# A change to a kernel

A Trainium2 kernel in raw Bass. Each change is traced through the code before it is run; then its result is given, and at the end why.

## The inputs

The reference program's inputs, by name, type and shape:

~~~text
L0_attn_x: float32 [1, 2048, 128]
L0_attn_wq: float32 [128, 128]
L0_attn_w_down: float32 [128, 64]
L0_attn_wk_up: float32 [64, 128]
L0_attn_wv_up: float32 [64, 128]
L0_attn_wo: float32 [128, 128]
L0_ffn_in_proj_w: float32 [384, 128]
L0_ffn_in_proj_b: float32 [384]
L0_ffn_out_proj_w: float32 [128, 128]
L0_ffn_out_proj_b: float32 [128]
L0_ffn_ln1_g: float32 [128]
L0_ffn_ln1_b: float32 [128]
L0_ffn_ln2_g: float32 [128]
L0_ffn_ln2_b: float32 [128]
L0_ffn_wg: float32 [128, 8]
L0_ffn_w1: float32 [8, 128, 512]
L0_ffn_b1: float32 [8, 512]
L0_ffn_w2: float32 [8, 512, 128]
L0_ffn_b2: float32 [8, 128]
~~~

## The kernel

This version passes the check below. Parts that the changes do not touch are left out, as marked.

~~~python
from contextlib import ExitStack
import numpy as np
import concourse.bass as bass
from concourse import mybir
from concourse.alu_op_type import AluOpType as ALU
ACT = mybir.ActivationFunctionType
AX = mybir.AxisListType.X
F32 = mybir.dt.float32
BF16 = mybir.dt.bfloat16
I32 = mybir.dt.int32
P = 128
D = 128
S = 2048
T = S // P
G = 4
GT = T // G
GW = GT * P
# ... lines 18 to 21 left out
H = 16
HD = D // H
NG = 4
GH = H // NG
# ... lines 26 to 28 left out
SCALE = float(HD) ** -0.5
SAFE = 40.0
MASKED = -1e30
Q_PIECE = (2, 0, 0, 0, 1, 1)
K_PIECE = (0, 1, 0, 2, 0, 1)
HALF = P // 2
PAIRS = H // 2
SHIFT_ROW = len(Q_PIECE) * HD
MASK_ROW = SHIFT_ROW + 3
PER_TILE = P // PAGE
USED = MASK_ROW + GT * (PER_TILE - 1)
VW = HD + 1
# ... lines 41 to 55 left out
FIRST_UNIT = [min(n for n, unit in enumerate(UNITS) if unit[1] == m) for m in range(len(GROUPS))]
LAST_UNIT = [max(n for n, unit in enumerate(UNITS) if unit[1] == m) for m in range(len(GROUPS))]
LAST_GROUP = [max(m for m, group in enumerate(GROUPS) if group[0] == k) for k in range(len(BLOCKS))]
SLOTS = 3
# ... lines 60 to 71 left out
EARLY_BANK = {step: 7 - GROUPS[m][0] % OB for m, step in EARLY_AT}
EXP_AFTER = {LAST_UNIT[m] + AHEAD + 1: i for m, (step, i) in EARLY_AT if step == "L"}
# ... lines 74 to 84 stand in the diff
    {
        "pe": "O3 A3 P3 C3 L3 R3 K3 B3 E12 E13 E14 E15",
        "act": "A3 M3 C3 L3 K3 B3 E12 E13 E14 E15",
# ... lines 88 to 93 left out
def build(nc, a, out):
    with ExitStack() as ctx:
        def sb(name, shape, dt=F32):
            return ctx.enter_context(nc.sbuf_tensor(name, shape, dt))
        def sem(name):
            return ctx.enter_context(nc.semaphore(name))
        ps = ctx.enter_context(nc.psum_tensor("ps", [P, 8, 512], F32))
        ident = sb("ident", [P, P])
# ... lines 102 to 104 left out
        neg_half = sb("neg_half", [P, GT])
# ... lines 106 to 111 left out
        w12 = sb("w12", [P, E * D])
        b12_big = sb("b12_big", [TE, GT, D])
# ... lines 114 to 120 stand in the diff
        xT = trio[:, 0:S]
        sin = trio[:, S:2 * S]
        cos = trio[:, 2 * S:3 * S]
# ... lines 124 to 126 left out
        rstd = sb("rstd", [P, T])
        neg_mean = sb("neg_mean", [P, T])
        offset = sb("offset", [P, T])
# ... lines 130 to 134 left out
        pick = sb("pick", [P, T, E])
        coefT = sb("coefT", [TE, G, P])
# ... lines 137 to 144 stand in the diff
            ((arena[:, 10240:11264], trio[:, 2 * S:2 * S + 1024]), (arena[:, 12288:13312], trio[:, 2 * S + 1024:3 * S])))
# ... lines 146 to 160 stand in the diff
        b1_t = fold[:, 12288:12320].rearrange("p (c e) -> p c e", c=FC)
        b12_cols = fold[:, 12320:12320 + TE].rearrange("p (t e) -> p t e", e=E)
# ... lines 163 to 168 left out
        v_st = sb("v_st", [P, T, H, VW])
        o_t = sb("o_t", [P, GW // VC, VC])
        attn_n = sb("attn_n", [P, GW // VC, VC])
        den = sb("den", [P, GW // VC])
# ... lines 173 to 182 stand in the diff
        topT = sb("topT", [GH * T, P])
        piece_dram = nc.dram_tensor("piece_dram", [2, len(Q_PIECE), HD, 2, PAIRS, S], BF16).ap()
        shift_dram = nc.dram_tensor("shift_dram", [H, S], F32).ap()
# ... lines 186 to 189 left out
        packed_in = [sem(f"packed_in{c}") for c in range(G)]
        wo_in = sem("wo_in")
        const_in, mha_in, route_in, fold_in, att_in, rope_in, template_in = (sem(n) for n in
            ("const_in", "mha_in", "route_in", "fold_in", "att_in", "rope_in", "template_in"))
        prep_pool, prep_dve, prep_act, prep_mm = (sem(n) for n in ("prep_pool", "prep_dve", "prep_act", "prep_mm"))
        ln_part, ln_stats, ln_var, ln_rstd, ln_offset, normed = ([sem(f"{n}_{kind}") for kind in ("rows", "ln1", "ln2", "attn")]
            for n in ("ln_part", "ln_stats", "ln_var", "ln_rstd", "ln_offset", "normed"))
        turned, copied = ([sem(f"{n}_{kind}") for kind in ("rows", "y1", "out", "attn")] for n in ("turned", "copied"))
        mha_mm, mha_read, logit_mm = sem("mha_mm"), sem("mha_read"), sem("logit_mm")
        max_ready, kept, high_mm, low_mm = (sem(n) for n in ("max_ready", "kept", "high_mm", "low_mm"))
        route, logit_sub, exp_ready, pick_ready, place_mm, coef_ready, coef_mm, coefT_ready = (sem(n) for n in
            ("route", "logit_sub", "exp_ready", "pick_ready", "place_mm", "coef_ready", "coef_mm", "coefT_ready"))
        xb_ready, bias_mm, bias_read = (sem(n) for n in ("xb_ready", "bias_mm", "bias_read"))
        high_ready, pair_ready, quad_ready, z_ready = (sem(n) for n in
# ... lines 204 to 216 stand in the diff
        out_mm, stored = sem("out_mm"), sem("stored")
        block = ctx.enter_context(nc.Block())
        ROWS, LN1, LN2, ATTN = range(4)
        Y1, OUT = 1, 2
        CHAIN, BIAS, MISC = 4, 6, 7
        def cols(g):
            return slice(GW * g, GW * (g + 1))
        def bank_tiles(b):
            return ps[:, b, :].rearrange("p (t d) -> p t d", d=D)
        def rows_of(v, n=GT):
            return v.unsqueeze(1).to_broadcast([P, n, D])
        def group(g):
            return slice(GT * g, GT * (g + 1))
        def by_head(w):
            return w.rearrange("p (pair two d) -> p d two pair", two=2, d=HD)
        def by_half(w):
# ... lines 233 to 246 stand in the diff
                sp.dma_start(x_tm[:, group(g), :],
                             a["x"][cols(g), :].rearrange("(t p) d -> p t d", p=P)).then_inc(x_in[g], 16)
# ... lines 249 to 254 left out
            for dst, src in ((g1c[:], a["g1c"]), (wg[:], a["wg"]), (tri_bf[:], a["tri"].bitcast(BF16)),
                             (rank[:], a["rank"].partition_broadcast(P))):
                sp.dma_start(dst, src).then_inc(route_in, 16)
# ... lines 258 to 264 stand in the diff
                sp.dma_start(w2[:, e, :, :], a["w2"][e].rearrange("(p c) d -> p c d", c=FC)).then_inc(w_in[e], 16)
            for dst, src in ((wqo[:, 0, :], a["wq"]), (wdu[:, 0, :], a["w_downT"]),
                             (wdu[:, 1, :], a["wk_up"]), (wdu[:, 2, :], a["wv_up"])):
                sp.dma_start(dst, src).then_inc(att_in, 16)
            for h in range(GH):
                sp.dma_start(wqo[VC * h:VC * (h + 1), 1, :],
                             a["wo"].rearrange("(g h d) n -> h g d n", g=NG, h=GH)[h]).then_inc(wo_in, 16)
            for i, dst in enumerate((cos, sin)):
# ... lines 273 to 282 stand in the diff
                        src = piece_dram[side, :, :, half, from_pairs, where].rearrange("b d p n -> (b d) p n")
                        sp.dma_start(packed[HALF * half:HALF * half + SHIFT_ROW, side, pairs, where], src).then_inc(done, 16)
# ... lines 285 to 316 stand in the diff
                    sp.dma_start(packed[at:at + 1, 0, 0:GH // 2, :], none).then_inc(max_in, 16)
                sp.sem_inc(top_out, 16)
                with sp.Fori(0, NG) as g:
# ... lines 320 to 322 left out
                    dst = shift_dram[bass.ds(g * GH, GH), :].rearrange("h (t p) -> (h t) p", p=P)
# ... lines 324 to 345 left out
        def _(pool):
# ... lines 347 to 362 left out
            def add_experts(n, t):
# ... lines 364 to 368 left out
                pool.tensor_tensor(q, pair[n][:, t % 2, 0:2 * D], pair[n][:, t % 2, 2 * D:4 * D],
                                   ALU.add).then_inc(quad_ready, 1)
                pool.wait_ge(quad_ready, 2 * k + 1)
                pool.tensor_tensor(q[:, 0:D], q[:, 0:D], q[:, D:2 * D], ALU.add).then_inc(quad_ready, 1)
# ... lines 373 to 379 stand in the diff
                    ins = pool.tensor_scalar(y[:, t, :], y[:, t, :], rstd[:, t:t + 1], offset[:, t:t + 1], ALU.mult, ALU.add)
                ins.then_inc(normed[kind], 1)
            pool.memset(neg_half[:], -0.5).then_inc(prep_pool, 1)
            pool.wait_ge(prep_pool, 1)
            def feed_forward(n):
                for step, g in steps(n, "pool"):
# ... lines 386 to 399 left out
                    elif step == "E":
# ... lines 401 to 407 stand in the diff
                ln_rsqrt(LN1, 1, g)
                normalise(LN1, 1, g)
# ... lines 410 to 420 left out
        def _(act):
            def normalise(kind, n, g, src, dst):
                act.wait_ge(ln_offset[kind], 2 * (normed_groups(kind) * n + g) + 2)
                for t in range(GT * g, GT * (g + 1)):
                    ins = nc.scalar.activation(dst[:, t, :], src[:, t, :], ACT.Identity,
                                               bias=offset[:, t:t + 1], scale=rstd[:, t:t + 1])
                ins.then_inc(normed[kind], 1)
            def copy_turned(kind, n, g, bank, dst):
                act.wait_ge(turned[kind], G * n + g + 1)
                nc.scalar.activation(dst[:, cols(g)], ps[:, bank, :], ACT.Copy).then_inc(copied[kind], 1)
# ... lines 431 to 433 left out
            def feed_forward(n):
                for step, g in steps(n, "act"):
# ... lines 436 to 440 left out
                    elif step == "C":
                        act.wait_ge(route_in, 16 * ROUTE)
                        act.wait_ge(turned[Y1], q + 1)
                        nc.scalar.activation(y1T[n][:, cols(g)], ps[:, bank, :], ACT.Identity,
                                             bias=g1c[:, 1:2], scale=g1c[:, 0:1]).then_inc(copied[Y1], 1)
                    elif step == "L":
                        gate_exp(n, g)
                    elif step == "D":
                        act.wait_ge(prep_mm, 4 + g)
                        nc.scalar.activation(w12[:, 512 * g:512 * (g + 1)], ps[:, g, :], ACT.Copy).then_inc(prep_act, 1)
                    elif step == "K":
                        act.wait_ge(coef_mm, q + 1)
                        nc.scalar.activation(coefT[:, g, :], ps[0:TE, MISC, P * (2 + g % 2):P * (3 + g % 2)],
# ... lines 454 to 460 stand in the diff
                        act.wait_ge(coef_ready, G * n + t // GT + 1)
                        if t >= 2:
                            act.wait_ge(pair_ready, k - 1)
                        for e in range(E // 2, E):
                            cut = slice(D * (e - E // 2), D * (e - E // 2 + 1))
                            ins = nc.scalar.activation(prod[n][:, t % 2, cut], ps[:, t % 2, cut], ACT.Copy,
                                                       scale=coef[n][:, t, e:e + 1])
                        ins.then_inc(high_ready, 1)
# ... lines 469 to 495 stand in the diff
                    act.wait_ge(pv_done, UNITS[n - PB][1] + 1)
                at = 2 * (n % SLOTS)
                nc.scalar.activation(pexp[:, n % PB, :], ps[:, at:at + 2, :].rearrange("p b n -> p (b n)"), ACT.Exp,
                                     scale=SCALE).then_inc(exp_done, 1)
# ... lines 500 to 503 left out
        def _(dve):
# ... lines 505 to 580 left out
            def feed_forward(n):
                for step, g in steps(n, "dve"):
# ... lines 583 to 603 left out
                    elif step == "D":
                        dve.wait_ge(fold_in, 16 * FOLD)
                        dve.wait_ge(prep_mm, 6)
                        dve.tensor_tensor(b12_cols, ps[:, 2, 0:E].unsqueeze(1).to_broadcast([P, GT, E]),
                                          b2_t.unsqueeze(1).to_broadcast([P, GT, E]), ALU.add).then_inc(prep_dve, 1)
                    elif step == "H":
                        dve.wait_ge(prep_mm, 7)
                        dve.wait_ge(const_in, 16 * SMALL)
# ... lines 612 to 623 stand in the diff
                            dve.tensor_tensor(y[:, tt, :], y[:, tt, :], rows_of(lnb[:, 0, :]), ALU.mult).then_inc(z_part, 1)
                            dve.wait_ge(z_part, q + 1)
                            dve.wait_ge(xb_ready, q + 1)
                            dve.tensor_tensor(x_tm[:, tt, :], y[:, tt, :], xb[n][:, tt, :], ALU.add).then_inc(x_new[0], 1)
                        else:
# ... lines 629 to 636 left out
                            for t in range(GT * g, GT * (g + 1)):
                                ins = dve.scalar_tensor_tensor(x_tm[:, t, :], y[:, t, :], rstd[:, t:t + 1], xb[n][:, t, :],
                                                               ALU.mult, ALU.add)
                            ins.then_inc(x_new[2 * n], 1)
                        if n == 0:
# ... lines 642 to 706 stand in the diff
                dve.memset(top[:, GH * T:P], 0.0).then_inc(max_read, 2)
# ... lines 708 to 719 left out
                dve.wait_ge(true_shift, 1)
                dve.tensor_tensor(shift_rest, shift, shift3[:, 0, :], ALU.subtract).then_inc(true_shift, 1)
                dve.wait_ge(true_shift, 2)
                dve.tensor_copy(shift3[:, 1, :], shift_rest).then_inc(true_shift, 1)
# ... lines 724 to 730 stand in the diff
                if k:
# ... lines 732 to 738 left out
                dve.tensor_tensor(attn_n[:, :, HD * g:HD * (g + 1)], o_t[:, :, 0:HD],
                                  den[:].unsqueeze(2).to_broadcast([P, GW // VC, HD]), ALU.mult).then_inc(o_read, 1)
                if g == NG - 1:
                    dve.wait_ge(o_read, k + 1)
                    dve.transpose(oT[:, cols(c)], attn_n[:].rearrange("p t v -> p (t v)")).then_inc(copied[OUT], 1)
            def early(step, i):
                bank, q, k = EARLY_BANK[step, i], G + i, T + i
                if step == "O":
                    if i == 0:
                        dve.wait_ge(piece_out, 16 * 2 * STORE_DMAS * G)
                    add_attention(i, bank)
                    row_stats(1, i)
                elif step == "A":
                    dve.wait_ge(turned[ROWS], q + 1)
                    dve.tensor_copy(xT[:, cols(i)], ps[:, bank, :]).then_inc(copied[ROWS], 1)
# ... lines 754 to 763 left out
                elif step == "K":
                    dve.wait_ge(coef_mm, q + 1)
# ... lines 766 to 772 stand in the diff
                        dve.wait_ge(pair_ready, k - 1)
                    for e in range(E // 2, E):
                        cut = slice(D * (e - E // 2), D * (e - E // 2 + 1))
# ... lines 776 to 792 left out
        def _(pe):
            def by_tile(bank, g, lhs, rhs, done):
                for k in range(GT):
                    n = P * (GT * g + k)
                    ins = pe.matmul(ps[:, bank, D * k:D * (k + 1)], lhs[:, n:n + P], rhs, start=True, stop=True)
                ins.then_inc(done, 1)
# ... lines 799 to 805 left out
            def turn_rows(kind, g, src, bank):
                for k in range(GT):
                    ins = pe.transpose(ps[:, bank, P * k:P * (k + 1)], src[:, GT * g + k, :], ident[:])
                ins.then_inc(turned[kind], 1)
# ... lines 810 to 852 left out
            def feed_forward(n):
                for step, g in steps(n, "pe"):
# ... lines 855 to 912 left out
                    elif step == "E":
# ... lines 914 to 917 left out
                        if t >= 2:
                            pe.wait_ge(high_ready, k - 1)
                        experts(n, t, 1, t % 2)
                        if t >= 2:
# ... lines 922 to 958 stand in the diff
                pe.sem_inc(top_mm, 1)
                with pe.Fori(0, NG) as gg:
                    pe.wait_ge(max_in, gg * (16 * PACK_DMAS) + 16 * (SHIFT_DMAS + PACK_DMAS))
                    pe.wait_ge(top_ready, gg + 1)
                    for m in range(GH * T):
                        h, t = m // T, m % T
                        pe.wait_ge(max_read, gg * (GH * T) + m + 1)
                        rows = slice(HALF * (h % 2), HALF * (h % 2) + SHIFT_ROW)
# ... lines 967 to 978 left out
                    pe.transpose(ps[:, 0, 0:P], top[:], ident[:]).then_inc(top_mm, 1)
                pe.wait_ge(top_ready, 1 + NG)
                pe.wait_ge(shift_out, 16 * 2)
            def scores(n):
# ... lines 983 to 989 stand in the diff
                    for b in range(2):
                        h, j, q, w, col = banks[b][i]
                        rows = slice(HALF * b, HALF * b + (USED if j >= GT * c else MASK_ROW))
# ... lines 993 to 1021 left out
            def early(at, step, i):
# ... lines 1023 to 1042 left out
                    turn_coef(1, i, bank)
                elif step == "B":
# ... lines 1045 to 1051 stand in the diff
                while done < min(LAST_UNIT[m] + AHEAD, len(UNITS)):
                    scores(done)
                    done += 1
# ... lines 1055 to 1060 left out
PREP_MM, PREP_DVE = 8, 7
def bf16_bits(x):
    return (x.astype(np.float32).view(np.uint32) >> 16).astype(np.uint16)
def constants():
    inv = 1.0 / 10000.0 ** (np.arange(0, HD, 2, dtype=np.float32) / HD)
    ang = np.outer(np.arange(S, dtype=np.float32), inv)
# ... lines 1067 to 1072 stand in the diff
    k_side[0:3] = 1
    for i in range(GT):
        for r in range(1, PER_TILE):
            at = MASK_ROW - SHIFT_ROW + i * (PER_TILE - 1) + r - 1
            q_side[at] = (tile == i) & (page < r)
            k_side[at] = np.where((tile == i) & (page == r), MASKED, 0.0)
    return {
        "ident": np.eye(P, dtype=np.float32),
        "centre": (np.eye(P) - 1.0 / D).astype(np.float32),
        "tri": bf16_bits(np.stack([np.triu(np.ones((P, P))), np.ones((P, P))], axis=1)),
        "tile_is": (te[:TE, None] // E == np.arange(GT)[None, :]).astype(np.float32),
# ... lines 1084 to 1089 stand in the diff
    import concourse.bacc as _bacc
    from concourse.bass_utils import run_bass_kernel_spmd as _run
    v = {k: np.asarray(x) for k, x in inputs.items()}
# ... lines 1093 to 1112 left out
~~~

## The check

Each version is built for the chip and then run in the instruction-level simulator with its race detector on. The run must end, and the outputs must be finite and agree with the reference within bounds. A version can fail by a data race, a semaphore race, a deadlock, NaN or inf, wrong values, a read of memory that it has not written, or a refusal by the build. The simulator fills memory that was never written with NaN and refuses most reads of bytes that still belong to an earlier tile.

## Change 1, to the kernel above

~~~diff
--- before.py
+++ after.py
@@ -74,11 +74,14 @@
 ORDER = (
     {
         "pe": "A0 W0 A1 P0 P1 D0 C0 D1 D2 L0 A2 C1 P2 R0 A3 D3 P3 K0 D4 L1 D5 D6 D7 R1 H0 K1 C2 C3 B0 E0 E1 L2 "
-              "E2 E3 B1 R2 E4 E5 K2 E6 E7 L3 B2 E8 E9 R3 E10 E11 K3 E12 E13 B3 E14 T0 E15 T1 T2 T3",
+              "E2 E3 B1 R2 E4 E5 K2 E6 E7 L3 B2 E8 E9 R3 E10 E11 K3 E12 E13 B3 E14 T0 E15 J0 J1 Q0 Q1 T1 J2 N0 J3 V0 "
+              "N1 Q2 T2 Q3 J4 N2 J5 V1 N3 Q4 T3 Q5 J6 N4 J7 V2 N5 Q6 Q7 N6 V3 N7",
         "act": "A0 A1 M0 M1 C0 L0 A2 C1 A3 D0 K0 M2 L1 M3 D1 K1 C2 C3 B0 E0 E1 E2 L2 E3 B1 E4 E5 K2 V0 E6 E7 L3 "
-               "B2 S0 E8 E9 E10 E11 K3 E12 V1 E13 B3 E14 T0 E15 V2 S1 T1 S2 T2 S3 T3",
+               "B2 S0 E8 E9 E10 E11 K3 E12 V1 E13 B3 E14 T0 E15 V2 S1 G0 G1 T1 I0 S2 I1 Y0 U0 T2 G2 G3 I2 S3 I3 Y1 U1 "
+               "T3 G4 G5 I4 I5 Y2 U2 G6 G7 I6 I7 Y3 U3",
         "dve": "X0 X1 W0 X2 P0 P1 X3 L0 R0 P2 K0 P3 L1 R1 D0 K1 H0 E0 E1 L2 E2 R2 E3 K2 Z0 E4 E5 F0 L3 E6 E7 R3 "
-               "E8 E9 K3 Z1 E10 E11 E12 F1 E13 Z2 E14 E15 F2 Z3 F3",
+               "E8 E9 K3 Z1 E10 E11 E12 F1 E13 Z2 E14 E15 J0 J1 F2 I0 I1 Z3 Y0 J2 Y1 U0 J3 U1 F3 I2 I3 J4 Y2 Y3 U2 "
+               "J5 U3 I4 J6 I5 Y4 J7 Y5 U4 U5 I6 I7 Y6 Y7 U6 U7",
         "pool": "X0 X1 X2 P0 P1 X3 D0 B0 B1 B2 B3 P2 P3 E0 E1 E2 E3 Z0 E4 E5 F0 E6 E7 E8 E9 Z1 E10 E11 E12 E13 Z2 "
                 "F1 E14 E15 F2 Z3 F3",
     },
@@ -114,7 +117,7 @@
         wqo = sb("wqo", [P, 2, D])
         wdu = sb("wdu", [64, 3, D])
         wkv = sb("wkv", [P, 2, D])
-        wsw = sb("wsw", [P, 2, D])
+        swap = sb("swap", [P, P])
         wq = sb("wq", [P, D])
         x_tm = sb("x_tm", [P, T, D])
         trio = sb("trio", [P, 3 * S])
@@ -137,8 +140,8 @@
         arena = sb("arena", [P, 14336])
         def rows(k):
             return arena[:, S * k:S * (k + 1)].rearrange("p (t d) -> p t d", d=D)
-        xn, y = rows(0), rows(1)
-        base = rows(2), arena[:, 4096:5120].rearrange("p (t d) -> p t d", d=D)
+        xn, y = arena[:, 0:1024].rearrange("p (t d) -> p t d", d=D), rows(1)
+        base = arena[:, 4096:5120].rearrange("p (t d) -> p t d", d=D)
         xb = rows(3), rows(0)
         y1T = arena[:, 4 * S:5 * S], trio[:, S:2 * S]
         prod, pair = ([v.rearrange("p (b n) -> p b n", b=2) for v in both] for both in
@@ -146,15 +149,17 @@
         quad = [arena[:, at:at + 512].rearrange("p (b n) -> p b n", b=2) for at in (13312, 5120)]
         logit, expo, coef, ranked = ([arena[:, at + P * k:at + P * (k + 1)].rearrange("p (t e) -> p t e", e=E)
                                       for at in (13824, 5632)] for k in range(4))
-        piece = arena[:, 0:6144].bitcast(BF16).rearrange("p (s k n) -> p s k n", s=2, k=3)
         pexp = arena[:, 6144:14336].rearrange("p (b n) -> p b n", b=PB)
-        rope = arena[:, 6144:10240].rearrange("p (b k n) -> p b k n", b=2, k=4)
-        square = arena[:, 10240:12288].bitcast(BF16).rearrange("p (w n) -> p w n", w=2 * G)
+        rope = [arena[:, at:at + 1024].rearrange("p (k n) -> p k n", k=2) for at in (1024, 5120)]
+        rest = arena[:, 11264:12288].rearrange("p (b n) -> p b n", b=2)
         shift = arena[0:H, 9216:11264]
         shift_rest = arena[0:H, 11264:13312]
         shift3 = arena[0:H, 6144:9216].bitcast(BF16).rearrange("h (k n) -> h k n", k=3)
         oT = trio[:, 0:S]
         packed = sb("packed", [P, 2, PAIRS, S], BF16)
+        spare = [packed[:, i // PAIRS, i % PAIRS, GW * (G - 1):S] for i in range(14)]
+        piece = [spare[3 * i:3 * i + 3] for i in range(4)]
+        square = spare[12:14]
         fold = packed[:].rearrange("p b h n -> p (b h n)").bitcast(F32)
         w1T = fold[:, 0:4096].rearrange("p (e c d) -> p e c d", e=E, c=FC)
         w2 = fold[:, 4096:8192].rearrange("p (e c d) -> p e c d", e=E, c=FC)
@@ -173,10 +178,9 @@
         head_of = sb("head_of", [P, H], BF16)
         longest = sb("longest", [H, 2, G])
         bound_k = sb("bound_k", [H, G + 1])
-        bound_qk = sb("bound_qk", [H, G])
-        worst = sb("worst", [H, G + 1])
+        bound_q = sb("bound_q", [H, 1])
         line = sb("line", [H, G])
-        beyond = sb("beyond", [H, 2])
+        within = sb("within", [H, 1])
         shift_row = sb("shift_row", [H, S], BF16)
         flag = sb("flag", [1, 1], I32)
         top = sb("top", [P, P])
@@ -204,13 +208,13 @@
             ("high_ready", "pair_ready", "quad_ready", "z_ready"))
         z_part = sem("z_part")
         x_new = [sem(f"x_new_{after}") for after in ("ffn0", "attn", "ffn1")]
-        proj_mm, rope_part, rotated, high_piece, rest_ready, mid_piece, low_piece = (sem(n) for n in
-            ("proj_mm", "rope_part", "rotated", "high_piece", "rest_ready", "mid_piece", "low_piece"))
-        v_mm, v_ready, v_ones, piece_out, o_clear = (sem(n) for n in ("v_mm", "v_ready", "v_ones", "piece_out", "o_clear"))
+        proj_mm, rope_part, rot_mm, high_piece, rest_ready, mid_piece, low_piece = (sem(n) for n in
+            ("proj_mm", "rope_part", "rot_mm", "high_piece", "rest_ready", "mid_piece", "low_piece"))
+        v_mm, v_ready, v_ones, piece_out = (sem(n) for n in ("v_mm", "v_ready", "v_ones", "piece_out"))
         max_in, max_mm, max_read, top_mm, top_ready, top_out = (sem(n) for n in
             ("max_in", "max_mm", "max_read", "top_mm", "top_ready", "top_out"))
-        squared, norm_mm, bound, beyond_mm, flag_ready, true_shift = (sem(n) for n in
-            ("squared", "norm_mm", "bound", "beyond_mm", "flag_ready", "true_shift"))
+        squared, norm_mm, bound, row_ready, within_mm, flag_ready, true_shift = (sem(n) for n in
+            ("squared", "norm_mm", "bound", "row_ready", "within_mm", "flag_ready", "true_shift"))
         row_out, shift_in, shift3_out, shift_out = (sem(n) for n in ("row_out", "shift_in", "shift3_out", "shift_out"))
         score_mm, exp_done, pv_done = sem("score_mm"), sem("exp_done"), sem("pv_done")
         o_turned, den_ready, o_read = (sem(n) for n in ("o_turned", "den_ready", "o_read"))
@@ -233,14 +237,18 @@
             return w.rearrange("p (d two pair) -> p d two pair", two=2, d=HD)
         def normed_groups(kind):
             return {ROWS: 0, LN2: G - 1}.get(kind, G)
-        def base_rows(n, g):
-            return base[n][:, GT * (g % 2):GT * (g % 2 + 1), :] if n else base[0][:, group(g), :]
-        def base_tile(n, t):
-            return base[n][:, t % (2 * GT) if n else t, :]
-        SMALL, MHA, ROUTE, FOLD = 3, 6, 4, 2
+        def chunk_of_two(v, g):
+            return v[:, GT * (g % 2):GT * (g % 2 + 1), :]
+        SMALL, MHA, ROUTE, FOLD = 4, 6, 4, 2
         PACK_DMAS, SHIFT_DMAS = 4, 2
         STORE_DMAS = len(set(Q_PIECE))
-        BOUNDS, BOUND_NORMS, BOUND_SHIFT = 7, 2, 5
+        BOUNDS, BOUND_LINE = 4, 3
+        TEMPLATE_DMAS = 4
+        ONE, TWO = 4, 5
+        def packed_dmas(g):
+            return PACK_DMAS + SHIFT_DMAS + (TEMPLATE_DMAS if g == G - 1 else 0)
+        def pair_of(w):
+            return (0, 2, 6)[w % 3]
         @block.sync
         def _(sp):
             def load_x(g):
@@ -258,7 +266,7 @@
             sp.dma_start(b1_t, a["b1_t"]).then_inc(fold_in, 16)
             sp.dma_start(b2_t, a["b2_t"]).then_inc(fold_in, 16)
             for dst, src in ((lnb[:], a["lnb"].partition_broadcast(P)), (tile_is[:], a["tile_is"]),
-                             (head_of[:], a["head_of"].bitcast(BF16))):
+                             (head_of[:], a["head_of"].bitcast(BF16)), (swap[:], a["swap"])):
                 sp.dma_start(dst, src).then_inc(const_in, 16)
             for e in range(E):
                 sp.dma_start(w1T[:, e, :, :], a["w1T"][e].rearrange("(p c) d -> p c d", c=FC)).then_inc(w_in[e], 16)
@@ -273,10 +281,13 @@
                 sp.dma_start(dst, a["rope"][i]).then_inc(rope_in, 16)
             sp.wait_ge(prep_mm, PREP_MM)
             sp.wait_ge(prep_dve, PREP_DVE)
-            for side in range(2):
-                for half in range(2):
-                    src = a["template"][side].bitcast(BF16).unsqueeze(1).to_broadcast([USED - SHIFT_ROW, PAIRS, S])
-                    sp.dma_start(packed[HALF * half + SHIFT_ROW:HALF * half + USED, side, :, :], src).then_inc(template_in, 16)
+            def load_template(where, done):
+                n = len(range(S)[where])
+                for side in range(2):
+                    for half in range(2):
+                        src = a["template"][side].bitcast(BF16)[:, where].unsqueeze(1).to_broadcast([USED - SHIFT_ROW, PAIRS, n])
+                        sp.dma_start(packed[HALF * half + SHIFT_ROW:HALF * half + USED, side, :, where], src).then_inc(done, 16)
+            load_template(slice(0, GW * (G - 1)), template_in)
             def load_packed(from_pairs, pairs, where, done):
                 for side in range(2):
                     for half in range(2):
@@ -285,32 +296,39 @@
             def load_shift_row(g):
                 sp.wait_ge(row_out, 16 * (g + 1))
                 if g == 0:
-                    sp.wait_ge(template_in, 16 * 2 * 2)
+                    sp.wait_ge(template_in, 16 * TEMPLATE_DMAS)
+                if g == G - 1:
+                    sp.wait_ge(packed_in[g], 16 * (PACK_DMAS + TEMPLATE_DMAS))
                 for half in range(2):
                     at = HALF * half + SHIFT_ROW
                     sp.dma_start(packed[at:at + 1, 0, :, cols(g)],
                                  row_dram[PAIRS * half:PAIRS * (half + 1), cols(g)].unsqueeze(0)).then_inc(packed_in[g], 16)
             for g in range(G):
-                for side, pieces in enumerate((Q_PIECE, K_PIECE)):
-                    sp.wait_ge(low_piece, 2 * g + side + 1)
+                for side, pieces in ((1, K_PIECE), (0, Q_PIECE)):
+                    w = 2 * g + 1 - side
+                    sp.wait_ge(low_piece, w + 1)
                     for k in range(3):
                         at = [b for b, of in enumerate(pieces) if of == k]
                         step = at[1] - at[0] if len(at) > 1 else 1
                         dst = piece_dram[side, at[0]:at[-1] + 1:step, :, :, :, cols(g)].rearrange("b d two p n -> (d two p) b n")
-                        src = piece[:, side, k, cols(g)].unsqueeze(1).to_broadcast([P, len(at), GW])
+                        src = piece[w % 4][k].unsqueeze(1).to_broadcast([P, len(at), GW])
                         sp.dma_start(dst, src).then_inc(piece_out, 16)
                 sp.wait_ge(piece_out, 16 * 2 * STORE_DMAS * (g + 1))
+                if g == G - 1:
+                    sp.wait_ge(norm_mm, 2 * G)
                 load_packed(slice(0, PAIRS), slice(0, PAIRS), cols(g), packed_in[g])
+                if g == G - 1:
+                    load_template(cols(g), packed_in[g])
                 if g >= 1:
                     load_shift_row(g - 1)
-                sp.wait_ge(bound, BOUNDS * g + BOUND_SHIFT)
+                sp.wait_ge(row_ready, g + 1)
                 sp.dma_start(row_dram[:, cols(g)], shift_row[:, cols(g)]).then_inc(row_out, 16)
             load_shift_row(G - 1)
             sp.wait_ge(flag_ready, 1)
             beyond_safe = sp.value_load(flag[0:1, 0:1], min_val=0, max_val=H)
             with sp.If(beyond_safe > 0):
                 for g in range(G):
-                    sp.wait_ge(packed_in[g], 16 * (PACK_DMAS + SHIFT_DMAS))
+                    sp.wait_ge(packed_in[g], 16 * packed_dmas(g))
                 for half in range(2):
                     at = HALF * half + SHIFT_ROW
                     none = a["template"][0, 0:1].bitcast(BF16).unsqueeze(1).to_broadcast([1, GH // 2, S])
@@ -373,7 +391,7 @@
                 pool.wait_ge(quad_ready, 2 * k + 2)
                 if t % GT == 0:
                     pool.wait_ge(bias_read, G * n + t // GT + 1)
-                pool.tensor_tensor(y[:, t, :], q[:, 0:D], base_tile(n, t), ALU.add).then_inc(z_ready, 1)
+                pool.tensor_tensor(y[:, t, :], q[:, 0:D], base[:, t % (2 * GT), :], ALU.add).then_inc(z_ready, 1)
             def normalise(kind, n, g):
                 pool.wait_ge(ln_offset[kind], 2 * (normed_groups(kind) * n + g) + 2)
                 for t in range(GT * g, GT * (g + 1)):
@@ -401,7 +419,7 @@
                         add_experts(n, g)
             feed_forward(0)
             pool.memset(v_st[:, :, :, HD:VW], 1.0).then_inc(v_ones, 1)
-            pool.wait_ge(piece_out, 16 * 2 * STORE_DMAS * G)
+            pool.wait_ge(rot_mm, 2 * G)
             for g in range(EARLY):
                 ln_rsqrt(ROWS, 1, g)
                 add_bias(1, g)
@@ -454,7 +472,9 @@
                                              ACT.Copy).then_inc(coefT_ready, 1)
                     elif step == "B":
                         act.wait_ge(bias_mm, q + 1)
-                        nc.scalar.activation(base_rows(n, g), bank_tiles(BIAS), ACT.Copy).then_inc(bias_read, 1)
+                        if n == 0 and g >= 2:
+                            act.wait_ge(z_ready, GT * (g - 1))
+                        nc.scalar.activation(chunk_of_two(base, g), bank_tiles(BIAS), ACT.Copy).then_inc(bias_read, 1)
                     elif step == "E":
                         t, k = g, T * n + g
                         act.wait_ge(high_mm, k + 1)
@@ -469,27 +489,39 @@
                     elif step == "V":
                         normalise(LN2, n, g, y, y)
                     elif step == "S":
-                        normalise(ATTN, n, g, x_tm, xn)
+                        if g >= 2:
+                            act.wait_ge(turned[ATTN], g - 1)
+                        act.wait_ge(ln_offset[ATTN], 2 * g + 2)
+                        for t in range(GT):
+                            ins = nc.scalar.activation(xn[:, GT * (g % 2) + t, :], x_tm[:, GT * g + t, :], ACT.Identity,
+                                                       bias=offset[:, GT * g + t:GT * g + t + 1],
+                                                       scale=rstd[:, GT * g + t:GT * g + t + 1])
+                        ins.then_inc(normed[ATTN], 1)
                     elif step == "T":
-                        copy_turned(ATTN, n, g, bank, xT)
+                        copy_turned(ATTN, n, g, ONE, xT)
+                    elif step == "G":
+                        w = g
+                        act.wait_ge(rot_mm, w + 1)
+                        if w >= 4:
+                            act.wait_ge(piece_out, 16 * STORE_DMAS * (w - 3))
+                        nc.scalar.activation(piece[w % 4][0], ps[:, pair_of(w) + 1, :], ACT.Copy).then_inc(high_piece, 1)
+                        if w >= 2:
+                            act.wait_ge(norm_mm, w - 1)
+                        nc.scalar.activation(square[w % 2], ps[:, pair_of(w) + 1, :], ACT.Square).then_inc(squared, 1)
+                    elif step == "I":
+                        act.wait_ge(rest_ready, g + 1)
+                        nc.scalar.activation(piece[g % 4][1], rest[:, g % 2, :], ACT.Copy).then_inc(mid_piece, 1)
+                    elif step == "Y":
+                        act.wait_ge(v_mm, g + 1)
+                        nc.scalar.activation(v_st[:, group(g), :, 0:HD],
+                                             ps[:, ONE, :].rearrange("p (t h d) -> p t h d", h=H, d=HD),
+                                             ACT.Copy).then_inc(v_ready, 1)
+                    elif step == "U":
+                        act.wait_ge(norm_mm, 2 * g + 2)
+                        act.wait_ge(bound, BOUNDS * (g + 1))
+                        nc.scalar.activation(shift_row[:, cols(g)], ps[0:H, TWO, :], ACT.Identity, bias=line[:, g:g + 1],
+                                             scale=-0.51).then_inc(row_ready, 1)
             feed_forward(0)
-            def take_values(g):
-                act.wait_ge(v_mm, g + 1)
-                nc.scalar.activation(v_st[:, group(g), :, 0:HD],
-                                     ps[:, 4 * (g % 2) + 1, :].rearrange("p (t h d) -> p t h d", h=H, d=HD),
-                                     ACT.Copy).then_inc(v_ready, 1)
-            for w in range(2 * G + 1):
-                if w < 2 * G:
-                    act.wait_ge(rotated, w + 1)
-                    nc.scalar.activation(piece[:, w % 2, 0, cols(w // 2)], rope[:, w % 2, 2, :],
-                                         ACT.Copy).then_inc(high_piece, 1)
-                    nc.scalar.activation(square[:, w, :], rope[:, w % 2, 2, :], ACT.Square).then_inc(squared, 1)
-                if w >= 1:
-                    act.wait_ge(rest_ready, w)
-                    nc.scalar.activation(piece[:, (w - 1) % 2, 1, cols((w - 1) // 2)], rope[:, (w - 1) % 2, 3, :],
-                                         ACT.Copy).then_inc(mid_piece, 1)
-                if w >= 2 and w % 2 == 0:
-                    take_values(w // 2 - 1)
             for n in range(len(UNITS)):
                 act.wait_ge(score_mm, n + 1)
                 if n >= PB:
@@ -612,12 +644,48 @@
                         dve.tensor_tensor(b12_big[:], ps[0:TE, 2, P:2 * P].unsqueeze(1).to_broadcast([TE, GT, D]),
                                           tile_is[:].unsqueeze(2).to_broadcast([TE, GT, D]), ALU.mult).then_inc(prep_dve, 1)
                         dve.wait_ge(prep_mm, 8)
+                        dve.wait_ge(att_in, 16 * 4)
+                        dve.tensor_copy(by_half(wq[:]), by_head(wqo[:, 0, :]))
+                        dve.memset(bound_k[:, 0:1], 0.0)
                         dve.tensor_copy(by_half(wkv[:, 0, :]), by_head(ps[:, 3, 0:D]))
                         dve.tensor_copy(wkv[:, 1, :], ps[:, 3, D:2 * D]).then_inc(prep_dve, 1)
                     elif step == "E":
                         low_experts(n, g, 2 + g % 2)
                     elif step == "Z":
                         out_stats(n, g)
+                    elif step == "J":
+                        w = g
+                        if w == 0:
+                            dve.wait_ge(rope_in, 16 * 2)
+                        dve.wait_ge(proj_mm, w + 1)
+                        if w >= 2:
+                            dve.wait_ge(rot_mm, w - 1)
+                        for k, table in enumerate((cos, sin)):
+                            dve.tensor_tensor(rope[w % 2][:, k, :], ps[:, pair_of(w), :], table[:, cols(w // 2)],
+                                              ALU.mult).then_inc(rope_part, 1)
+                    elif step == "I":
+                        w = g
+                        dve.wait_ge(high_piece, w + 1)
+                        dve.wait_ge(squared, w + 1)
+                        if w >= 2:
+                            dve.wait_ge(low_piece, w - 1)
+                        dve.tensor_tensor(rest[:, w % 2, :], ps[:, pair_of(w) + 1, :], piece[w % 4][0],
+                                          ALU.subtract).then_inc(rest_ready, 1)
+                    elif step == "Y":
+                        w = g
+                        dve.wait_ge(mid_piece, w + 1)
+                        dve.tensor_tensor(piece[w % 4][2], rest[:, w % 2, :], piece[w % 4][1],
+                                          ALU.subtract).then_inc(low_piece, 1)
+                    elif step == "U":
+                        w, c, at = g, g // 2, BOUNDS * (g // 2)
+                        dve.wait_ge(norm_mm, w + 1)
+                        dve.tensor_reduce(longest[:, w % 2, c:c + 1], ps[0:H, TWO, :], AX, ALU.max).then_inc(bound, 1)
+                        if w % 2 == 0:
+                            dve.wait_ge(bound, at + 1)
+                            dve.tensor_tensor(bound_k[:, c + 1:c + 2], bound_k[:, c:c + 1], longest[:, 0, c:c + 1],
+                                              ALU.max).then_inc(bound, 1)
+                            dve.wait_ge(bound, at + 2)
+                            dve.tensor_scalar(line[:, c:c + 1], bound_k[:, c + 1:c + 2], -0.51, None, ALU.mult).then_inc(bound, 1)
                     elif step == "F":
                         if g < G - 1:
                             dve.wait_ge(normed[LN2], g + 1)
@@ -642,65 +710,12 @@
                             dve.wait_ge(x_new[0], g + 1)
                             ln_stats_of(ATTN, n, g, x_tm)
             feed_forward(0)
-            dve.wait_ge(att_in, 16 * 4)
-            dve.tensor_copy(by_half(wq[:]), by_head(wqo[:, 0, :])).then_inc(prep_dve, 1)
-            dve.wait_ge(prep_dve, PREP_DVE + 1)
-            for k, w in enumerate((wq[:], wkv[:, 0, :])):
-                even_odd = w.rearrange("p (n two head) -> p n two head", two=2, head=H)
-                to = wsw[:, k, :].rearrange("p (n two head) -> p n two head", two=2, head=H)
-                dve.tensor_scalar(to[:, :, 0, :], even_odd[:, :, 1, :], -1.0, None, ALU.mult).then_inc(prep_dve, 1)
-                dve.tensor_copy(to[:, :, 1, :], even_odd[:, :, 0, :]).then_inc(prep_dve, 1)
-            dve.wait_ge(rope_in, 16 * 2)
-            dve.memset(bound_k[:, 0:1], 0.0)
-            dve.memset(worst[:, 0:1], 0.0)
-            def bound_rows(g):
-                at = BOUNDS * g
-                norms = [ps[0:H, 4 * (g % 2) + 2 * side, :] for side in range(2)]
-                for side in range(2):
-                    dve.wait_ge(norm_mm, 2 * g + side + 1)
-                    dve.tensor_reduce(longest[:, side, g:g + 1], norms[side], AX, ALU.max).then_inc(bound, 1)
-                dve.wait_ge(bound, at + 2)
-                dve.tensor_tensor(bound_k[:, g + 1:g + 2], bound_k[:, g:g + 1], longest[:, 1, g:g + 1], ALU.max).then_inc(bound, 1)
-                dve.wait_ge(bound, at + 3)
-                dve.tensor_scalar(line[:, g:g + 1], bound_k[:, g + 1:g + 2], -0.51, None, ALU.mult).then_inc(bound, 1)
-                dve.wait_ge(bound, at + 4)
-                dve.tensor_scalar(shift_row[:, cols(g)], norms[0], -0.51, line[:, g:g + 1], ALU.mult, ALU.add).then_inc(bound, 1)
-                dve.tensor_tensor(bound_qk[:, g:g + 1], longest[:, 0, g:g + 1], bound_k[:, g + 1:g + 2], ALU.add).then_inc(bound, 1)
-                dve.wait_ge(bound, at + 6)
-                dve.tensor_tensor(worst[:, g + 1:g + 2], worst[:, g:g + 1], bound_qk[:, g:g + 1], ALU.max).then_inc(bound, 1)
-            for w in range(2 * G + 2):
-                if w < 2 * G:
-                    g, side = w // 2, w % 2
-                    dve.wait_ge(proj_mm, w + 1)
-                    for k, table in enumerate((cos, sin)):
-                        dve.tensor_tensor(rope[:, w % 2, k, :], ps[:, 4 * (g % 2) + 2 * side + k, :],
-                                          table[:, cols(g)], ALU.mult).then_inc(rope_part, 1)
-                    dve.wait_ge(rope_part, 2 * w + 2)
-                    if w >= 2:
-                        dve.wait_ge(rest_ready, w - 1)
-                        dve.wait_ge(squared, w - 1)
-                    dve.tensor_tensor(rope[:, w % 2, 2, :], rope[:, w % 2, 0, :], rope[:, w % 2, 1, :],
-                                      ALU.add).then_inc(rotated, 1)
-                if 1 <= w <= 2 * G:
-                    v = w - 1
-                    dve.wait_ge(high_piece, v + 1)
-                    if v >= 2:
-                        dve.wait_ge(low_piece, v - 1)
-                    dve.tensor_tensor(rope[:, v % 2, 3, :], rope[:, v % 2, 2, :], piece[:, v % 2, 0, cols(v // 2)],
-                                      ALU.subtract).then_inc(rest_ready, 1)
-                if w >= 2:
-                    v = w - 2
-                    dve.wait_ge(mid_piece, v + 1)
-                    dve.tensor_tensor(piece[:, v % 2, 2, cols(v // 2)], rope[:, v % 2, 3, :],
-                                      piece[:, v % 2, 1, cols(v // 2)], ALU.subtract).then_inc(low_piece, 1)
-                if w >= 3 and w % 2 == 1:
-                    bound_rows((w - 3) // 2)
             dve.wait_ge(bound, BOUNDS * G)
-            dve.tensor_scalar(beyond[:, 0:1], worst[:, G:G + 1], 2 * SAFE / SCALE, None, ALU.is_le).then_inc(bound, 1)
+            dve.tensor_reduce(bound_q[:], longest[:, 1, :], AX, ALU.max).then_inc(bound, 1)
             dve.wait_ge(bound, BOUNDS * G + 1)
-            dve.tensor_scalar(beyond[:, 1:2], beyond[:, 0:1], -1.0, 1.0, ALU.mult, ALU.add).then_inc(bound, 1)
-            dve.wait_ge(beyond_mm, 1)
-            dve.tensor_scalar(flag[:], ps[0:1, 0, 0:1], -2.0, None, ALU.mult).then_inc(flag_ready, 1)
+            dve.tensor_scalar(within[:], bound_q[:], bound_k[:, G:G + 1], 2 * SAFE / SCALE, ALU.add, ALU.is_le).then_inc(bound, 1)
+            dve.wait_ge(within_mm, 1)
+            dve.tensor_scalar(flag[:], ps[0:1, TWO, 0:1], 2.0, float(H), ALU.mult, ALU.add).then_inc(flag_ready, 1)
             dve.wait_ge(flag_ready, 1)
             beyond_safe = dve.value_load(flag[0:1, 0:1], min_val=0, max_val=H)
             with dve.If(beyond_safe > 0):
@@ -724,7 +739,6 @@
                 dve.wait_ge(true_shift, 3)
                 dve.tensor_tensor(shift3[:, 2, :], shift_rest, shift3[:, 1, :], ALU.subtract).then_inc(true_shift, 1)
                 dve.wait_ge(true_shift, 4)
-            dve.memset(ps[:, 6:8, :], 0.0).then_inc(o_clear, 1)
             def take_output(k):
                 c, g = BLOCKS[k]
                 dve.wait_ge(pv_done, LAST_GROUP[k] + 1)
@@ -766,7 +780,7 @@
                     dve.tensor_copy(coefT[:, i, :], ps[0:TE, bank, P * (2 + i % 2):P * (3 + i % 2)]).then_inc(coefT_ready, 1)
                 elif step == "B":
                     dve.wait_ge(bias_mm, q + 1)
-                    dve.tensor_copy(base_rows(1, i), bank_tiles(bank)).then_inc(bias_read, 1)
+                    dve.tensor_copy(chunk_of_two(base, i), bank_tiles(bank)).then_inc(bias_read, 1)
                 elif step == "H":
                     dve.wait_ge(high_mm, k + 1)
                     if i >= 2:
@@ -922,37 +936,56 @@
                             pe.wait_ge(pair_ready, k - 1)
                         experts(n, t, 0, 2 + t % 2)
                     elif step == "T":
-                        if g >= 2:
-                            pe.wait_ge(copied[ATTN], g - 1)
+                        if g == 1:
+                            pe.wait_ge(copied[ATTN], g)
+                        elif g >= 2:
+                            pe.wait_ge(v_ready, g - 1)
                         pe.wait_ge(normed[ATTN], g + 1)
-                        turn_rows(ATTN, g, xn, bank)
+                        for k in range(GT):
+                            ins = pe.transpose(ps[:, ONE, P * k:P * (k + 1)], xn[:, GT * (g % 2) + k, :], ident[:])
+                        ins.then_inc(turned[ATTN], 1)
+                    elif step == "J":
+                        w = g
+                        pe.wait_ge(copied[ATTN], w // 2 + 1)
+                        if w == 0:
+                            pe.wait_ge(high_ready, T)
+                        elif w == 1:
+                            pe.wait_ge(pair_ready, T)
+                        elif w == 2:
+                            pe.wait_ge(bias_read, G)
+                            pe.wait_ge(coefT_ready, G)
+                        else:
+                            pe.wait_ge(rope_part, 2 * (w - 3) + 2)
+                        pe.matmul(ps[:, pair_of(w), :], wq[:] if w % 2 else wkv[:, 0, :], xT[:, cols(w // 2)],
+                                  start=True, stop=True).then_inc(proj_mm, 1)
+                    elif step == "Q":
+                        w = g
+                        pe.wait_ge(rope_part, 2 * w + 2)
+                        if w >= 3:
+                            pe.wait_ge(squared, w - 2)
+                            pe.wait_ge(rest_ready, w - 2)
+                        pe.matmul(ps[:, pair_of(w) + 1, :], ident[:], rope[w % 2][:, 0, :], start=True, stop=False)
+                        pe.matmul(ps[:, pair_of(w) + 1, :], swap[:], rope[w % 2][:, 1, :], start=False,
+                                  stop=True).then_inc(rot_mm, 1)
+                    elif step == "N":
+                        w = g
+                        pe.wait_ge(squared, w + 1)
+                        if w % 2:
+                            pe.wait_ge(bound, BOUNDS * (w // 2) + BOUND_LINE)
+                        elif w:
+                            pe.wait_ge(bound, BOUNDS * (w // 2))
+                            pe.wait_ge(row_ready, w // 2)
+                        pe.matmul(ps[0:H, TWO, :], head_of[:], square[w % 2], start=True, stop=True).then_inc(norm_mm, 1)
+                    elif step == "V":
+                        pe.wait_ge(copied[ATTN], min(g + 2, G))
+                        if g == G - 1:
+                            pe.wait_ge(v_ready, g)
+                        by_tile(ONE, g, xT, wkv[:, 1, :], v_mm)
             feed_forward(0)
-            pe.wait_ge(prep_dve, PREP_DVE + 5)
-            def project(g):
-                pe.wait_ge(copied[ATTN], g + 1 if g == 0 else G)
-                if g >= 2:
-                    pe.wait_ge(bound, BOUNDS * (g - 2) + BOUND_SHIFT)
-                    pe.wait_ge(v_ready, g - 1)
-                    pe.wait_ge(rope_part, 4 * (g - 2) + 4)
-                for side in range(2):
-                    for k, lhs in enumerate(((wq[:], wsw[:, 0, :]), (wkv[:, 0, :], wsw[:, 1, :]))[side]):
-                        ins = pe.matmul(ps[:, 4 * (g % 2) + 2 * side + k, :], lhs, xT[:, cols(g)], start=True, stop=True)
-                    ins.then_inc(proj_mm, 1)
-            def norms_and_values(g):
-                for side in range(2):
-                    pe.wait_ge(squared, 2 * g + side + 1)
-                    pe.wait_ge(rope_part, 4 * g + 2 * side + 2)
-                    pe.matmul(ps[0:H, 4 * (g % 2) + 2 * side, :], head_of[:], square[:, 2 * g + side, :],
-                              start=True, stop=True).then_inc(norm_mm, 1)
-                by_tile(4 * (g % 2) + 1, g, xT, wkv[:, 1, :], v_mm)
-            for g in range(G + 1):
-                if g < G:
-                    project(g)
-                if g >= 1:
-                    norms_and_values(g - 1)
             pe.wait_ge(v_ready, G)
+            pe.wait_ge(row_ready, G)
             pe.wait_ge(bound, BOUNDS * G + 2)
-            pe.matmul(ps[0:1, 0, 0:1], beyond[:, 1:2], neg_half[0:H, 0:1], start=True, stop=True).then_inc(beyond_mm, 1)
+            pe.matmul(ps[0:1, TWO, 0:1], within[:], neg_half[0:H, 0:1], start=True, stop=True).then_inc(within_mm, 1)
             pe.wait_ge(flag_ready, 1)
             beyond_safe = pe.value_load(flag[0:1, 0:1], min_val=0, max_val=H)
             with pe.If(beyond_safe > 0):
@@ -983,7 +1016,7 @@
                 k, _, banks = UNITS[n]
                 c, g = BLOCKS[k]
                 if n == 0 or UNITS[n - 1][0] != k and g == 0:
-                    pe.wait_ge(packed_in[c], 16 * (PACK_DMAS + SHIFT_DMAS))
+                    pe.wait_ge(packed_in[c], 16 * packed_dmas(c))
                 if n >= SLOTS:
                     pe.wait_ge(exp_done, n - SLOTS + 1)
                 for i in range(len(banks[0])):
@@ -1045,7 +1078,7 @@
                     bias(1, i, bank)
                 else:
                     experts(1, i, int(step == "H"), bank)
-            pe.wait_ge(o_clear, 1)
+            pe.wait_ge(rest_ready, 2 * G)
             pe.wait_ge(v_ones, 1)
             done = 0
             for m in range(len(GROUPS)):
@@ -1067,6 +1100,9 @@
     rope = np.stack([np.cos(ang), np.sin(ang)]).astype(np.float32)
     rope = np.repeat(rope.transpose(0, 2, 1), 2 * H, axis=1)
     te = np.arange(P)
+    even = te // H % 2 == 0
+    swap = np.where(even[:, None] & (te[None, :] == te[:, None] + H), 1.0, 0.0)
+    swap -= np.where(~even[:, None] & (te[None, :] == te[:, None] - H), 1.0, 0.0)
     tile, page = np.arange(S) // P % GT, np.arange(S) % P // PAGE
     q_side = np.zeros((USED - SHIFT_ROW, S))
     k_side = np.zeros((USED - SHIFT_ROW, S))
@@ -1084,6 +1120,7 @@
         "rank": np.tile(E - np.arange(E, dtype=np.float32), T),
         "head_of": bf16_bits(te[:, None] % H == np.arange(H)[None, :]),
         "rope": rope,
+        "swap": swap.astype(np.float32),
         "template": bf16_bits(np.stack([q_side, k_side])),
     }
 def kernel(**inputs):
~~~

### Trace

1. Hunks, in order.
- ORDER: adds J, Q, N, V, G, I, Y, U steps to the `pe`, `act` and `dve` queues.
- `swap` replaces `wsw`.
- `xn` shrinks to arena 0:1024 and `base` to 4096:5120.
- `rope` moves to 1024 and 5120, `rest` to 11264:12288. `piece` and `square` move into `packed` columns 1536:2048.
- Bound buffers and semaphores are changed. `BOUNDS` is 4, `SMALL` is 4, ONE and TWO are banks 4 and 5, and `pair_of` gives banks 0, 2, 6.
- SP: the template load is split, K is stored before Q, and the last group's template is counted in `packed_in[3]`.
- Pool: `base` is indexed modulo 8 and the early wait becomes `rot_mm`.
- ACT, DVE, PE: the projection loops become steps. The `o_clear` memset goes.
- Constants: `swap` is added.

2. `swap` operand. It arrives on `const_in`, now four transfers with `SMALL = 4`. Even k feeds column k+H with +1, and odd k feeds column k-H with -1. `swap.T @ (x*sin)` therefore gives -x_odd·sin on even rows and +x_even·sin on odd rows. The identity matmul with `start=True` precedes it in the same bank and the swap matmul adds to it. Rotation is right.

3. `base` ring. ACT B2 waits `z_ready >= 4` and B3 waits 8, so tiles 0–3 and 4–7 are consumed before chunks 0 and 1 are rewritten. Pool reads `t % 8`. B2 stands after E7 on ACT, and Pool's first four tiles need only earlier steps. No cycle.

4. Arena overlap. `rope[0]` at 1024:2048 is clear of `xn` 0:1024. `rope[1]` at 5120:6144 overlays quad[1] and logit[1], which serve n=1. Pool's early work waits `rot_mm >= 8`, after the last rope read by PE. `rest` lies between prod[0] (ends 11264) and pair[0] (starts 12288). `xn` reuse at g=2 waits `turned[ATTN] >= 1`. Closed.

5. Banks. J0 takes bank 0 after `high_ready >= 16`, J1 bank 2 after `pair_ready >= 16`, and J2 bank 6 after `bias_read >= 4` and `coefT_ready >= 4`. J3 reuses bank 0 after `rope_part >= 2`. Q3 reuses bank 1 after `squared >= 1` and `rest_ready >= 1`. J7 waits `rope_part >= 10`. The DVE subtraction waits `squared`, so ACT and DVE do not read a bank together.

6. Bank 4. The order is T0, T1 (`copied >= 1`), V0 (`copied >= 2`), T2 (`v_ready >= 1`), V1 (`copied >= 3`), T3 (`v_ready >= 2`), V2 (4), V3 (`v_ready >= 3`). Every reader is finished before the next write.

7. Bank 5 and the bounds. Even w raises `bound` three times, odd w once: 4 per group. N1 waits 3, N2 waits `bound >= 4` and `row_ready >= 1`, and U0 on ACT waits 4. N7 waits 15. The tail waits 16, then 17 for the operand, and PE waits 18. With 16 heads within, the matmul gives -8 and the flag is 2·(-8)+16 = 0; with none it is 16 = H. Closed.

8. Could the queues deadlock? ACT G0 needs Q0, which needs DVE J0 and PE J0 after ACT T0; all stand earlier. ACT U0 needs N1, behind J2, J3 and V0: J2 needs ACT T1 (earlier), V0 the same, and N1 needs `bound` 3 from DVE U0, which waits for N0 and stands behind Y1, fed by ACT I1, earlier. In the middle, ACT U1 needs N3 (`bound` 7), from DVE U2 after Y3, whose mid piece comes from ACT I3, earlier. At the end U2 needs DVE U4, after J7 and Y5, fed by ACT I5, earlier. No cycle found.

9. `o_clear` removed. Do banks 6 and 7 hold NaN on rows the value matmul leaves? J2 and J5 write bank 6 over 128×512, and Q2 and Q5 write bank 7 the same way, so stale rows are finite. `rest_ready >= 8` ends DVE's reads. The value matmul's flags stand in lines left out. What the print shows is no NaN source.

10. Last group in `packed`. Loading cols(3) waits `piece_out >= 16*2*3*4 = 384` and `norm_mm >= 8`, so pieces and squares are finished with. The shift row for g=3 waits `16*(4+4) = 128`, which is all that has been issued. `packed_dmas(3) = 10`. Earlier template columns exclude 1536:2048. Closed.

11. `wq` is copied in DVE H without its own increment, but the later DVE copies carry one. PE's last expert steps depend on later DVE work, so J1 reads a finished `wq`.

12. Reuse of `piece`. There are four slots. ACT G has `if w >= 4: act.wait_ge(piece_out, 16 * STORE_DMAS * (w - 3))`, then writes `piece[w % 4][0]`. SP issues three transfers for w=0 and, once `low_piece >= 2`, three more for w=1, all on `piece_out`. SP waits on `piece_out` only after both sides: 96 for g=0. Is 48 at w=4 proof that the w=0 stores are finished?

13. At w=4, up to 96 can be outstanding: 48 from w=0 and 48 from w=1. The Trainium skill's DMA page says completion is not FIFO per issuing engine, and that two in-flight DMAs sharing one semaphore let a later one's engine completions fill the count. So 48 can be met by increments of w=1 while a w=0 store still reads `piece[0]`.

14. Does another chain order it? DVE Y1, giving `low_piece` 2, precedes ACT G4 through U1 and N3, so both store sets are allowed out by then. G4's other waits are `rot_mm >= 5` and `norm_mm >= 3`, which say nothing of stores. `row_ready` is raised by ACT itself. SP's 96 wait is not passed on to ACT before G4.

15. Other trips. w=5 waits 96, a full total, and SP issues g=1 only after 96, so it is sound. w=6 waits 144, where the full total through g=1 is 192, the same gap. w=7 waits 192, sound. The old kernel kept all groups' pieces in separate columns and had no such wait. Elsewhere `x_in[g]`, `w_in[e]` and `packed_in[g]` are split, and `row_out` has one transfer pending at a time.

16. Weighing. The arithmetic, banks and queue order hold. The fault is the partial-count wait at w=4 and w=6: different increments can meet it, and a data race on `piece` follows from it. Numeric results would probably still be right in a timed run, so the detector decides. The forecast is a semaphore race, with some doubt over whether the detector treats stores from one queue as ordered.

Verdict before the run: it fails with a semaphore race (chance of passing: 27 in 100).

### Result

The version failed with a semaphore race.

~~~text
SemaphoreRace: Activation (I-1013) waits for semaphore $196 piece_out >= 48, which can be met by SP (I-105) (incremented it to 16), SP (I-106) (incremented it to 32), SP (I-107) (incremented it to 48) and also by SP (I-105) (incremented it to 16), SP (I-106) (incremented it to 32), SP (I-107) (incremented it to 48), SP (I-109) (incremented it to 64), SP (I-110) (incremented it to 80), SP (I-111) (incremented it to 96), SP (I-126) (incremented it to 192): on hardware the wait may pass after either.
~~~

## Trying a fix

Steps 12 to 15 found it. The 48 on `$196 piece_out` is ACT step G at w=4; I-105 to I-107 are the w=0 stores, I-109 to I-111 those of w=1. At w=6, 144 has the same gap. Both need SP's full totals, 96 and 192.

~~~diff
--- before.py
+++ after.py
@@ -504,5 +504,5 @@
                         act.wait_ge(rot_mm, w + 1)
                         if w >= 4:
-                            act.wait_ge(piece_out, 16 * STORE_DMAS * (w - 3))
+                            act.wait_ge(piece_out, 16 * 2 * STORE_DMAS * (w // 2 - 1))
                         nc.scalar.activation(piece[w % 4][0], ps[:, pair_of(w) + 1, :], ACT.Copy).then_inc(high_piece, 1)
                         if w >= 2:
~~~

ACT now waits 96, 96, 192, 192 at w=4 to 7. SP issues each next group's stores only after the same total, so later increments follow the counted ones. No cycle appears: Y1 and Y3 need ACT I1 and I3, and SP needs ACT U0; all precede the longer waits at G4 and G6. The remaining risk is a second fault in banks or reused memory that the first race hid. Chance of passing: 82 in 100.

The patched version passed the check.

The run confirms a pass in the simulator; the patched version was not run on a chip. The patch cures the fault. It orders more than each slot's own reuse needs: G4 now also waits for w=1's stores and G6 for w=3's, whose slots are reused only at w=5 and w=7. "Both need SP's full totals" is too strong: a semaphore per slot would let 48 prove one slot's stores. The printed code shows no further place to mend.

## Why change 1 failed

The deciding rule is in the Trainium skill's DMA page: only a full count proves that data has landed, and transfers in flight together on one semaphore can fill each other's count. A chip could be harmed: G4 may overwrite `piece[0][0]` while a store still reads it (not run). Before the change each group's pieces had their own columns, so no slot was reused.

The trace in hindsight. The forecast before the run was right, and steps 12 to 15 decided it. Step 14 could have gone further: N3 waits for `bound` 7, which DVE U2 raises after Y3, so `low_piece` is already 4 before G4 and group 1's stores may be out too, which fits the 192 in the message. Those increments follow SP's wait for 96, so they come after all of w=0's; the ones that can stand in for w=0's are w=1's. The gap at w=6 (144 of 192) is real by the code but not named in the message; the patched version closes it by waiting for 192. On the doubt in step 16, the result shows that the detector does not take the increments of stores issued by SP to arrive in issue order. Step 9 rested on the value matmul's left-out lines.

To carry over. When a buffer becomes a ring of slots that DMAs drain, list every increment that may reach the semaphore of each reuse wait. An increment that the threshold does not count is safe when it is ordered after the wait or after the increments that the wait counts. If it is ordered after neither, the threshold does not prove that the slot's own transfers are done.
